# A change to a kernel

A Trainium2 kernel in Tile. Each change is traced through the code before it is run; then its result is given, and at the end why.

## The inputs

From the reference program:

~~~python
kernel_name = 'mk_decoder_preln_d2_seqx_r4_3fa9d4'
~~~

The reference program's inputs, by name, type and shape:

~~~text
x: float32 [32, 100, 256]
ctx_512: float32 [32, 361, 128]
L0_attn_Wq: float32 [16, 256, 64]
L0_attn_Wk: float32 [16, 256, 64]
L0_attn_Wv: float32 [16, 256, 64]
L0_attn_Wo: float32 [16, 64, 256]
L0_attn_bq: float32 [16, 64]
L0_attn_bk: float32 [16, 64]
L0_attn_bv: float32 [16, 64]
L0_attn_bo: float32 [256]
L0_xattn_Wq: float32 [256, 256]
L0_xattn_Wkv: float32 [512, 128]
L0_xattn_Wo: float32 [256, 256]
L0_ffn_gate_w: float32 [256, 8]
L0_ffn_Wg: float32 [8, 256, 704]
L0_ffn_Wu: float32 [8, 256, 704]
L0_ffn_Wd: float32 [8, 704, 256]
L0_ffn_Sg: float32 [256, 352]
L0_ffn_Su: float32 [256, 352]
L0_ffn_Sd: float32 [352, 256]
L1_attn_W1: float32 [256, 768]
L1_attn_b1: float32 [768]
L1_attn_W2: float32 [256, 256]
L1_attn_b2: float32 [256]
L1_xattn_Wq: float32 [256, 1024]
L1_xattn_Wk: float32 [128, 1024]
L1_xattn_Wv: float32 [128, 1024]
L1_xattn_Wo: float32 [1024, 256]
L1_xattn_bo: float32 [256]
L1_ffn_gate_weight: float32 [64, 256]
L1_ffn_e_bias: float32 [64]
L1_ffn_w1: float32 [64, 128, 256]
L1_ffn_w2: float32 [64, 256, 128]
L1_ffn_w3: float32 [64, 128, 256]
L1_ffn_shared_gate: float32 [256, 256]
L1_ffn_shared_up: float32 [256, 256]
L1_ffn_shared_down: float32 [256, 256]
~~~

## The kernel

This version passes the check below. Parts that the changes do not touch are left out, as marked.

~~~python
# ... lines 1 to 3 stand in the diff
from concourse import mybir
from concourse._compat import with_exitstack
from concourse.masks import make_identity
F32 = mybir.dt.float32
I32 = mybir.dt.int32
U32 = mybir.dt.uint32
AF = mybir.ActivationFunctionType
ALU = mybir.AluOpType
AX = mybir.AxisListType
P = 128
NB = 32
T = 100
NT = NB * T
D = 256
NK = D // P
H = 16
L = 361
KC = 121
NKC = 3
LP = KC * NKC
CD = 128
E0, I0, IS0 = 8, 704, 352
E1, F1, FS1 = 64, 128, 256
TOPK, NG, TG, CAP = 8, 8, 4, 256
SCALE1 = 2.5
BLK, BLK_BITS = 256, 8
NBLK = (2 * NT + E0 * (BLK - 1)) // BLK
WROW = NK * 2 * I0 + 6 * D
XROW = D + 1 + E1
RG = 4
# ... lines 34 to 36 left out
class Kernel:
    def __init__(self, ctx, tc, a):
# ... lines 39 to 42 left out
        self.wts = ctx.enter_context(tc.tile_pool(name="wts", bufs=1))
        self.lnp = ctx.enter_context(tc.tile_pool(name="ln", bufs=2))
        self.norms, self.norm_of = {}, {}
# ... lines 46 to 52 left out
    def banks(self, name, **n):
        self.n_banks = n
        return self.tc.tile_pool(name=f"ps{name}", bufs=1, space=bass.MemoryType.PSUM)
    def bank(self, tag):
        if tag not in self.n_banks:
            tag = "t"
        return self.psum.tile([P, 512], F32, tag=tag, name=f"ps_{tag}", bufs=self.n_banks[tag])
    def bank_s(self):
        return self.bank("s")
    def bank_t(self):
        return self.bank("t")
    def bank_m(self):
        return self.bank("m")
    def bank_z(self):
        return self.bank("z")
# ... lines 68 to 72 left out
    def mm(self, out, pairs):
        n = len(pairs)
        for i, (l, r) in enumerate(pairs):
            self.nc.tensor.matmul(out, lhsT=l, rhs=r, start=(i == 0), stop=(i == n - 1))
# ... lines 77 to 80 left out
    def mid(self, ap, n):
        p, f = ap.shape
        return ap.unsqueeze(1).to_broadcast([p, n, f])
    def last(self, ap, n):
        shape = list(ap.shape) + [n]
        return ap.unsqueeze(len(shape) - 1).to_broadcast(shape)
    def tri(self, pool, name, pattern, mult, on, off, base=0):
        t = pool.tile([T, T], F32, tag=name, name=name)
        self.nc.gpsimd.memset(t, on)
        self.nc.gpsimd.affine_select(
            out=t, in_=t, compare_op=ALU.is_ge, fill=off, base=base,
            pattern=[[pattern, T]], channel_multiplier=mult,
        )
        return t
    def norm_stats(self, b, n=8):
        nc, i = self.nc, b % n
        if i == 0:
            self.norm_of[n] = [
                self.lnp.tile([T, n, *k], F32, tag=f"{tag}{n}", name=tag)
                for tag, k in (("st", [6]), ("mv", [2]), ("rstd", []))
            ]
        st, mv, rstd = self.norm_of[n]
        self.norms[b] = mv[:, i, 0:1], rstd[:, i : i + 1]
        nc.vector.bn_stats(st[:, i, :], self.x[:, b, :])
        nc.vector.bn_aggr(mv[:, i, :], st[:, i, :])
        if i == n - 1:
            nc.vector.tensor_scalar_add(rstd, mv[:, :, 1], EPS)
# ... lines 108 to 122 stand in the diff
                )
        return xn
    def norm_turn(self, b, xn, bank):
        pt = bank[:, : NK * 2 * T].rearrange("p (k c) -> p k c", k=NK)
        for k in range(NK):
            for j in range(2):
                self.nc.tensor.transpose(
                    pt[:, k, j * T : (j + 1) * T],
                    xn[:, j, k * P : (k + 1) * P], self.ident[:T, :T],
                )
        self.evac(self.xnT[:, :, b * T : (b + 2) * T], pt)
    def xn_of(self, k, b, n=1):
        return self.xnT[:, k, b * T : (b + n) * T]
    def out_proj(self, b, zT, wo):
        nc = self.nc
        po = self.bank_m()[:T, :D]
        self.mm(po, [(zT[:, c, :], wo[:, c, :]) for c in range(zT.shape[1])])
        nc.vector.tensor_tensor(self.x[:, b, :], po, self.x[:, b, :], ALU.add)
# ... lines 141 to 147 stand in the diff
            wq, wk, wv = (v.rearrange("p (k n) -> p k n", k=NK) for v in (wq, wk, wv))
            wo = wo.rearrange("p (c n) -> p c n", c=8)
            for t, n in ((wq, "wq0"), (wk, "wk0"), (wv, "wv0"), (wo, "wo0")):
                nc.sync.dma_start(t, a[n].rearrange("(k p) n -> p k n", p=P))
            cp = st.enter_context(tc.tile_pool(name="c0a", bufs=1))
            pool = st.enter_context(tc.tile_pool(name="p0a", bufs=2))
# ... lines 154 to 159 left out
            keep = self.tri(cp, "keep", -1, 1, 1.0, 0.0)
            mask = cp.tile([T, T], U32, tag="mask", name="mask")
# ... lines 162 to 173 left out
            def proj(b0, c, ws, out, s):
# ... lines 175 to 182 left out
                for j in range(2):
                    bias = bqk[:, s, c + j : c + j + 1]
# ... lines 185 to 188 left out
            def vals(b, n):
# ... lines 190 to 192 left out
                at = slice(n * 512, (n + 1) * 512)
                self.mm(pm, [(self.xn_of(i, b), wv[:, i, at]) for i in range(NK)])
                nc.vector.tensor_tensor(v[b][:, at], pm, bv[:T, at], ALU.add)
            def scores(n):
                b, g = divmod(n, 2)
                cols = slice((b % 2) * T, (b % 2 + 1) * T)
# ... lines 199 to 216 left out
            def turn(n):
                t = p.pop(n)
                for j in range(2):
                    pt = self.bank_t()[:T, : 4 * T].rearrange("p (c t) -> p c t", c=4)
# ... lines 221 to 224 left out
            def values(n):
                b, g = divmod(n, 2)
                pz = self.bank_z()[:, : 4 * T].rearrange("p (c t) -> p c t", c=4)
                for c in range(4):
                    for j in range(2):
                        at = g * 512 + (2 * c + j) * 64
# ... lines 231 to 236 left out
            def next_norm(b):
                self.norm_turn(b, self.norm_rows(b), self.bank_m())
            with tc.manual_schedule(engines={mybir.EngineType.PE}):
# ... lines 240 to 246 left out
                last = 2 * NB
                for n in range(last + 2):
# ... lines 249 to 256 left out
                    if 0 < n <= last:
# ... lines 258 to 260 left out
                    if 0 < n <= last:
                        values(n - 1)
                    if g:
                        if b > 0:
                            self.out_proj(b - 1, zT.pop(b - 1), wo)
                            self.norm_stats(b - 1)
                    else:
                        i = b % 8
                        if i in (0, 5) and b + 8 < NB + i:
# ... lines 270 to 277 stand in the diff
            self.nc.gpsimd.memset(t[:, L:], 0.0)
        self.n_pe = 0
    def bank_p(self):
        return self.bank("t")
    def xattn_stream(self, lay):
        nc = self.nc
        GS, STEPS = 4, 4
        n_all = NB * STEPS
        e, eT, sums = {}, {}, {}
        def scores(n):
            b, g = divmod(n, STEPS)
# ... lines 289 to 291 left out
            for i in range(GS):
                p = self.bank("s")[:T, :L]
                q, k = lay.qk(b, GS * g + i)
                self.mm(p, [(q, k)])
# ... lines 296 to 306 left out
        def turn(n):
            for i in range(GS):
                pt = self.bank_p()[:KC, : NKC * T].rearrange("p (c t) -> p c t", c=NKC)
# ... lines 310 to 316 left out
        def values(n):
# ... lines 318 to 322 left out
            for i0 in range(0, GS, lay.z_rows):
                for c in range(NKC):
                    for i in range(i0, i0 + lay.z_rows):
                        out, v, first, last = lay.zv(b, GS * g + i, c)
# ... lines 327 to 331 left out
        with self.tc.manual_schedule(engines={mybir.EngineType.PE}):
# ... lines 333 to 342 left out
    def by_row(self, pool, r, n):
        per = r.shape[1] // n
        t = pool.tile([T, n, per, P // per], F32, tag="by_row", name="by_row", bufs=2)
        self.nc.scalar.copy(t, self.last(r.rearrange("t (c h) -> t c h", c=n), P // per))
        return t
    def row_scale(self, pool, by_row):
        nc = self.nc
        n = by_row.shape[1]
        pt = self.bank_p()[:, : n * T].rearrange("p (c t) -> p c t", c=n)
        for c in range(n):
            nc.tensor.transpose(
                pt[:, c, :], by_row[:, c].rearrange("p h d -> p (h d)"), self.ident[:T, :T]
            )
        rT = pool.tile([P, n, T], F32, tag="rT", name="rT", bufs=2)
        nc.scalar.copy(rT, pt)
        return rT
# ... lines 359 to 365 stand in the diff
            wo = w[:, 1024:1536].rearrange("p (c n) -> p c n", c=2)
            def heads(t):
                return t.rearrange("p (h d) -> p h d", h=H)
            xq = a["xq0"].rearrange("(k p) (h e) -> k p h e", p=P, e=32)
            for k in range(NK):
# ... lines 371 to 377 left out
            cp = st.enter_context(tc.tile_pool(name="c0x", bufs=1))
            pool = st.enter_context(tc.tile_pool(name="p0x", bufs=2))
            self.rows = self.wts.tile([P, 8192], F32, tag="wA", name="wAn")[:T, :].rearrange(
# ... lines 381 to 383 left out
            nc.gpsimd.iota(row[:, 0:1], pattern=[[0, 1]], base=0, channel_multiplier=1)
            nc.vector.tensor_single_scalar(row[:, 1:2], row[:, 0:1], 31, op=ALU.bitwise_and)
            nc.vector.tensor_single_scalar(row[:, 0:1], row[:, 0:1], 16, op=ALU.bitwise_and)
            at = cp.tile([P, 2], F32, tag="at", name="at")
            nc.vector.tensor_copy(at, row)
# ... lines 389 to 391 left out
            nc.vector.tensor_single_scalar(own[:, 0:1], at[:, 0:1], 0.0, op=ALU.is_equal)
            nc.vector.tensor_single_scalar(own[:, 1:2], at[:, 0:1], 16.0, op=ALU.is_equal)
            nc.vector.tensor_scalar_mul(quarter, own, 0.25)
            nc.vector.tensor_single_scalar(one[:, 0:1], at[:, 1:2], 16.0, op=ALU.is_equal)
            nc.vector.tensor_single_scalar(one[:, 1:2], at[:, 1:2], 0.0, op=ALU.is_equal)
            ones = cp.tile([KC, 2, 32], F32, tag="ones", name="ones")
            nc.gpsimd.memset(ones, 0.0)
            for j in range(2):
                nc.gpsimd.memset(ones[:, j, 16 * j : 16 * j + 16], 1.0)
# ... lines 401 to 408 stand in the diff
                nc.sync.dma_start(ctx[b], a["ctxT"][:, b, :])
            def queries(b0, c):
                if c == 0:
                    q[b0 // 4] = pool.tile([P, 2, 2, 4 * T], F32, tag="qT", name="qT")
                pm = self.bank_t()[:, : 4 * T]
                self.mm(pm, [(wq[:, k, c * P : (c + 1) * P], self.xn_of(k, b0, 4)) for k in range(NK)])
                t = q[b0 // 4]
                for j in range(2):
                    nc.scalar.activation(t[:, c, j, :], pm, AF.Copy, scale=quarter[:, j : j + 1])
            def keys(b, c):
                pm = self.bank_t()[:, :L]
                self.mm(pm, [(wk[:, c * P : (c + 1) * P], ctx[b][:, :L])])
                t = ks[b % 3]
                for j in range(2):
                    nc.scalar.activation(
                        t[:, c, j, :L], pm, AF.Identity, bias=one[:, j : j + 1], scale=own[:, j : j + 1]
                    )
            def vals(b, c0, n):
# ... lines 427 to 435 left out
            def rows_of(r):
                return slice(32 * r, 32 * r + 32)
            def scores(M, j):
                b, c = divmod(M, 2)
                cols = slice((b % 4) * T, (b % 4 + 1) * T)
                ps = [self.bank("r")[:T, :L] for _ in range(4)]
                for r in range(4):
                    self.mm(ps[r], [(q[b // 4][rows_of(r), c, j, cols], ks[b % 3][rows_of(r), c, j, :L])])
                m = ms[M % 3]
# ... lines 445 to 447 left out
            def maxima(M):
                b, c = divmod(M, 2)
                cols = slice((b % 4) * T, (b % 4 + 1) * T)
                pt = self.bank_t()[:, : 2 * T].rearrange("p (j t) -> p j t", j=2)
# ... lines 452 to 458 stand in the diff
                for i in range(NKC):
                    for r in range(4):
                        self.mm(ps[r][:, i * T : (i + 1) * T], [(
                            ks[b % 3][rows_of(r), c, j, i * KC : (i + 1) * KC], q2[M][rows_of(r), j, :]
                        )])
                t = e[M, j] = pool.tile([KC, 4, NKC, T], F32, tag="e", name="e", bufs=5)
                for r in range(4):
                    nc.scalar.activation(t[:, r], ps[r].rearrange("p (c t) -> p c t", c=NKC), AF.Exp)
                n = L - 2 * KC
                s = es[M, j] = pool.tile([KC, 4, T], F32, tag="es", name="es", bufs=4)
                nc.gpsimd.tensor_tensor(s, t[:, :, 0, :], t[:, :, 1, :], ALU.add)
                nc.gpsimd.tensor_tensor(s[:n], s[:n], t[:n, :, 2, :], ALU.add)
            def values(M):
                b, c = divmod(M, 2)
                pz = self.bank_t()[:, : 2 * T].rearrange("p (s t) -> p s t", s=2)
                for j in range(2):
                    t = e.pop((M, j))
                    for i in range(NKC):
                        for r in range(4):
                            nc.tensor.matmul(
                                pz[rows_of(r), 0, :], lhsT=vs[b % 3][:, i, 8 * c + 2 * r + j, :],
                                rhs=t[:, r, i, :], start=(j == 0 and i == 0), stop=(j == 1 and i == NKC - 1),
                            )
                for j in range(2):
                    t = es.pop((M, j))
                    for r in range(4):
                        nc.tensor.matmul(
                            pz[rows_of(r), 1, :], lhsT=ones[:, j, :], rhs=t[:, r, :],
# ... lines 487 to 490 left out
                nc.vector.reciprocal(zs[:, 1, :], zs[:, 1, :])
                if c == 0:
                    zT[b] = pool.tile([P, 2, T], F32, tag="zT", name="zT")
                nc.gpsimd.tensor_tensor(zT[b][:, c, :], zs[:, 0, :], zs[:, 1, :], ALU.mult)
            def out(b):
                po = self.bank_t()[:T, :D]
# ... lines 497 to 506 stand in the diff
                    k0, k1 = (lambda: keys(b + 1, 0)), (lambda: keys(b + 1, 1))
                    v0, v1 = (lambda: vals(b + 1, 0, 2)), (lambda: vals(b + 1, 2, 1))
# ... lines 509 to 520 stand in the diff
                for c in range(2):
                    queries(0, c)
                for c in range(2):
                    keys(0, c)
                vals(0, 0, 2)
                vals(0, 2, 1)
                last = 2 * NB
                for M in range(last + 2):
                    b, c = divmod(M, 2)
                    if c == 0:
                        if b + 2 < NB:
                            load(b + 2)
# ... lines 533 to 538 stand in the diff
                        if j and M > 1:
                            values(M - 2)
                        if ex[3 * c + 2 * j]:
                            ex[3 * c + 2 * j]()
                        if 0 < M <= last:
# ... lines 544 to 552 stand in the diff
        wq = w[:, :2048].rearrange("p (k n) -> p k n", k=NK)
        wk, wv = w[:, 2048:3072], w[:, 3072:4096]
        wo = w[:, 4096:6144].rearrange("p (c n) -> p c n", c=8)
# ... lines 556 to 559 left out
        self.w1x = wq, wk, wv, wo
    def l1_xattn(self):
        nc, tc, a = self.nc, self.tc, self.a
# ... lines 563 to 569 stand in the diff
                self.expert_weights(i, self.we0.tile([P, 2, 768], F32, tag=f"we{i}", name=f"we{i}"))
            self.expert_weights(2, self.pairs_of(self.wa1, 6144, 1)[0])
            wb = self.wts.tile([P, 3584], F32, tag="wB", name="wBx")
            self.probs([wb[:T, i * LP : (i + 1) * LP] for i in range(8)])
            pool = st.enter_context(tc.tile_pool(name="p1x", bufs=2))
            me = self
            class Lay:
# ... lines 577 to 583 left out
                def queries(s, b0, c):
                    if c == 0:
                        s.q[b0 // 2] = pool.tile([P, 8, 2 * T], F32, tag="qT", name="qT")
                    pm = me.bank_p()[:, : 4 * T].rearrange("p (c t) -> p c t", c=2)
                    for j in range(2):
                        me.mm(pm[:, j, :], [
                            (wq[:, k, (c + j) * P : (c + j + 1) * P], me.xn_of(k, b0, 2))
                            for k in range(NK)
                        ])
                    nc.vector.tensor_scalar_mul(s.q[b0 // 2][:, c : c + 2, :], pm, 0.125)
# ... lines 594 to 607 left out
                def qk(s, b, h):
                    rows = slice(64 * (h % 2), 64 * (h % 2) + 64)
                    at = slice((b % 2) * T, (b % 2 + 1) * T)
# ... lines 611 to 623 left out
                def between(s, n, sums):
                    b, g = divmod(n, 4)
                    part, of = {3: (0, b), 1: (1, b - 1)}.get(g, (0, -1))
# ... lines 627 to 656 left out
    def l1_attn_weights(self):
# ... lines 658 to 662 left out
        for t, n in ((wk, "wk1"), (wq, "wq1")):
            src = a[n].rearrange("(k p) (h e) -> k p h e", p=P, e=32)
            for k in range(NK):
# ... lines 666 to 677 left out
        rows = []
        for i, n in enumerate(("bv1", "bo1", "xbo1")):
            rows.append(w[:, 2056 + i * D : 2056 + (i + 1) * D])
            nc.sync.dma_start(rows[i], a[n].partition_broadcast(P))
        self.w1a = wk, wq, wv, wo, b, *rows
# ... lines 683 to 689 stand in the diff
            keep = self.tri(cp, "keepT", 1, -1, 1.0, 0.0)
            row = cp.tile([P, 2], I32, tag="row", name="row")
            nc.gpsimd.iota(row[:, 0:1], pattern=[[0, 1]], base=0, channel_multiplier=1)
            nc.vector.tensor_single_scalar(row[:, 1:2], row[:, 0:1], 16, op=ALU.bitwise_and)
            at = cp.tile([P, 1], F32, tag="at", name="at")
            nc.vector.tensor_copy(at, row[:, 1:2])
            own = cp.tile([P, 2], F32, tag="own", name="own")
            nc.vector.tensor_single_scalar(own[:, 0:1], at, 0.0, op=ALU.is_equal)
            nc.vector.tensor_single_scalar(own[:, 1:2], at, 16.0, op=ALU.is_equal)
            bias = cp.tile([P, 3, 2], F32, tag="bias", name="bias")
            for j in range(2):
                nc.vector.tensor_scalar(bias[:, j, :], bqk[:, 0, :], own[:, j : j + 1], None, ALU.mult)
            nc.vector.tensor_copy(bias[:, 2, :], bqk[:, 2, :])
            vs = [cp.tile([T, H, 32], F32, tag=f"v{i}", name=f"v{i}") for i in range(3)]
            for v in vs:
                nc.gpsimd.memset(v, 0.0)
            q, k, s, zT, later = {}, {}, {}, {}, []
# ... lines 707 to 739 left out
            def scores(b):
                cols = slice((b % 4) * T, (b % 4 + 1) * T)
# ... lines 742 to 767 left out
            def next_norm(b, eng):
                xn = pool.tile([T, 2, D], F32, tag="xn", name="xnx")
                for j in range(2):
                    self.norm_row(b + j, xn[:, j, :], eng)
                for j in range(2):
                    nc.gpsimd.tensor_tensor(self.x[:, b + j, :], self.x[:, b + j, :], xbo[:T, :], ALU.add)
                return lambda: self.norm_turn(b, xn, self.bank_m())
# ... lines 775 to 815 left out
    def glu(self, pool, b0, wg, wu, wd, chunks, add):
        nc = self.nc
        n = len(chunks)
        hT = pool.tile([P, n, 4 * T], F32, tag="hT", name="hT")
        for i, (c0, c) in enumerate(chunks):
            pg, pu = self.bank_s()[:c, : 4 * T], self.bank_t()[:c, : 4 * T]
            for p, ws in ((pg, wg), (pu, wu)):
                self.mm(p, [(ws[:, k, c0 : c0 + c], self.xn_of(k, b0, 4)) for k in range(NK)])
            g = pool.tile([P, 4 * T], F32, tag="g", name="g", bufs=3)
            nc.scalar.activation(g[:c, :], pg, AF.Silu)
            nc.vector.tensor_tensor(hT[:c, i, :], pu, g[:c, :], ALU.mult)
        for b in range(b0, b0 + 4):
            pd = self.bank_m()[:T, :D]
            at = slice((b - b0) * T, (b - b0 + 1) * T)
            self.mm(pd, [(hT[:c, i, at], wd[:c, i, :]) for i, (_, c) in enumerate(chunks)])
            add(b, pd)
    def stage_weights(self):
        nc, a = self.nc, self.a
        dram = self.ctx.enter_context(
            self.tc.tile_pool(name="dram0", bufs=1, space=bass.MemoryType.DRAM)
# ... lines 836 to 839 left out
        with self.tc.tile_pool(name="zero", bufs=1) as zp:
# ... lines 841 to 845 left out
        for e in range(E0):
            row = self.w_d[e * P : (e + 1) * P, :]
            for k in range(NK):
                for j, n in enumerate(("wg0", "wu0")):
# ... lines 850 to 855 left out
            o = 2 * NK * I0
# ... lines 857 to 860 left out
                nc.sync.dma_start(row[64 * j : 64 * j + 64, o + 5 * D :], src[640:, :])
    def l0_ffn(self):
        nc, tc, a = self.nc, self.tc, self.a
# ... lines 864 to 874 stand in the diff
            sd = w[:, 2 * NK * IS0 : 2 * NK * IS0 + 3 * D].rearrange("p (c n) -> p c n", c=3)
            nc.sync.dma_start(sg, a["sg0"].rearrange("(k p) i -> p k i", p=P))
            nc.sync.dma_start(su, a["su0"].rearrange("(k p) i -> p k i", p=P))
# ... lines 878 to 885 stand in the diff
                    in_=xn[:, b, :], in_offset=None,
                    bounds_check=NBLK * BLK - 1, oob_is_err=True,
# ... lines 888 to 899 stand in the diff
            slot1 = self.wa1.bitcast(I32)[:T, o : o + 2 * NB].rearrange("t (b k) -> t b k", k=2)
            pr21 = self.wa1[:T, o + 2 * NB : o + 4 * NB].rearrange("t (k b) -> t k b", k=2)
            nc.vector.tensor_copy(slot1, slot)
            nc.vector.tensor_copy(pr21, pr2)
            self.picked0 = slot1, pr21
            hs = [cp.tile([P, 6, BLK], F32, tag=f"h{i}", name=f"h{i}") for i in range(2)]
            for h in hs:
                nc.gpsimd.memset(h[64:, 5, :], 0.0)
            for j in range(NBLK):
                self.block0(pool, j, wid, hs[j % 2], sent)
    def gather0(self, pool, b):
        nc = self.nc
        slot, pr2 = self.picked0
        for k in range(2):
            y = pool.tile([T, D], F32, tag="yk", name="yk", bufs=8)
            nc.gpsimd.indirect_dma_start(
                out=y, out_offset=None, in_=self.y_d[:, :],
                in_offset=bass.IndirectOffsetOnAxis(ap=slot[:, b, k : k + 1], axis=0),
# ... lines 918 to 922 left out
    def block0(self, pool, j, wid, h, sent):
# ... lines 924 to 931 left out
        got = nc.sync.dma_start(
# ... lines 933 to 940 left out
        pt = self.bank_t().rearrange("p (k s) -> p k s", k=NK)
# ... lines 942 to 948 left out
        for c in range(6):
            ps = self.bank_s()
            if c < 5:
# ... lines 952 to 958 left out
                nc.vector.tensor_tensor(h[:, c, :], ps[:, BLK:], g, ALU.mult)
            else:
                self.mm(ps[:, :BLK], [
                    (w[:, k * 2 * I0 + 1280 : (k + 1) * 2 * I0], xT[:, k, :]) for k in range(NK)
                ])
                u = pool.tile([64, BLK], F32, tag="u", name="u")
                nc.vector.tensor_copy(u, ps[64:, :BLK])
                g = pool.tile([P, BLK], F32, tag="g", name="g", bufs=3)
                nc.scalar.activation(g[:64, :], ps[:64, :BLK], AF.Silu)
                nc.vector.tensor_tensor(h[:64, 5, :], u, g[:64, :], ALU.mult)
        py = self.bank_m()
        o = 2 * NK * I0
        for s in range(2):
            self.mm(py[:, s * D : (s + 1) * D], [
                (h[:, c, s * P : (s + 1) * P], w[:, o + c * D : o + (c + 1) * D]) for c in range(6)
            ])
        y = pool.tile([P, 2, D], F32, tag="y", name="y")
        self.evac(y, py.rearrange("p (s d) -> p s d", s=2))
# ... lines 977 to 1029 stand in the diff
        nc.vector.tensor_copy(blocks, count)
        nc.vector.tensor_copy(ends[0], blocks)
        i, n = 0, 1
        while n < E0:
            nc.vector.tensor_copy(ends[1 - i][:, :n], ends[i][:, :n])
            nc.vector.tensor_tensor(ends[1 - i][:, n:], ends[i][:, n:], ends[i][:, :-n], ALU.add)
            i, n = 1 - i, 2 * n
        ends = ends[i]
# ... lines 1038 to 1048 stand in the diff
            nc.vector.tensor_tensor(hot[k], hot[k], pos, ALU.mult)
            nc.vector.tensor_reduce(slots[:, :, k], hot[k], AX.X, ALU.add)
        nc.vector.tensor_copy(slot, slots)
        jo = cp.tile([P, NBLK], F32, tag="jo", name="jo")
        nc.gpsimd.iota(jo, pattern=[[1, NBLK]], base=0, channel_multiplier=0,
                       allow_small_or_imprecise_dtypes=True)
        past = cp.tile([P, NBLK, E0], F32, tag="past", name="past")
        nc.vector.tensor_tensor(past, self.last(jo, E0), self.mid(ends, NBLK), ALU.is_ge)
        widf = cp.tile([P, NBLK], F32, tag="widf", name="widf")
        nc.vector.tensor_reduce(widf, past, AX.X, ALU.add)
        nc.vector.tensor_scalar(widf, widf, float(E0 - 1), float(P), ALU.min, ALU.mult)
        row = cp.tile([P, 1], F32, tag="row", name="row")
        nc.gpsimd.iota(row, pattern=[[0, 1]], base=0, channel_multiplier=1,
                       allow_small_or_imprecise_dtypes=True)
        nc.vector.tensor_scalar(widf, widf, row[:, 0:1], None, ALU.add)
        wid = cp.tile([P, NBLK], I32, tag="wid", name="wid")
        nc.vector.tensor_copy(wid, widf)
        return slot, pr2, wid
    def fill_places(self):
        nc = self.nc
        dram = self.ctx.enter_context(
            self.tc.tile_pool(name="dram1", bufs=1, space=bass.MemoryType.DRAM)
# ... lines 1071 to 1073 left out
        with self.tc.tile_pool(name="fill", bufs=1) as cp:
# ... lines 1075 to 1085 left out
    def route_begin(self):
        nc = self.nc
        rp = self.rp = self.ctx.enter_context(self.tc.tile_pool(name="route", bufs=1))
        gw = self.gw1 = rp.tile([P, NK, E1], F32, tag="gw", name="gw")
# ... lines 1090 to 1092 left out
        self.ones1 = rp.tile([T, T], F32, tag="ones", name="ones")
        nc.gpsimd.memset(self.ones1, 1.0)
        self.place1 = rp.tile([T, E1], F32, tag="place1", name="place1")
        nc.gpsimd.iota(self.place1, pattern=[[CAP, E1]], base=1, channel_multiplier=0,
                       allow_small_or_imprecise_dtypes=True)
        self.tok = rp.tile([T, NB], I32, tag="tok", name="tok")
        nc.gpsimd.iota(self.tok, pattern=[[T, NB]], base=0, channel_multiplier=1)
        self.acc = rp.tile([T, RG + 1, E1], F32, tag="acc", name="acc")
# ... lines 1101 to 1103 left out
    def route(self, b0, G):
        nc, tc, rp = self.nc, self.tc, self.rp
        def t3(name, *shape, dt=F32):
            return rp.tile([T, RG, *shape], dt, tag=name, name=name)[:, :G]
# ... lines 1108 to 1110 left out
            xr = self.lnp.tile([T, 2, XROW], F32, tag="xn", name="xr2")
# ... lines 1112 to 1119 left out
        pr = self.bank_t()[:T, : G * E1].rearrange("p (b e) -> p b e", b=G)
# ... lines 1121 to 1144 left out
        gs = m1.rearrange("p (b g) -> p b g", b=G)
        top, gm = t3("top", 8), t3("gm", NG)
# ... lines 1147 to 1167 left out
        sel = tmp
        nc.vector.tensor_scalar(sel, eq, LOW, None, ALU.is_equal)
        acc = self.acc
# ... lines 1171 to 1184 left out
        pp = self.bank_t()[:T, : G * E1].rearrange("p (b e) -> p b e", b=G)
# ... lines 1186 to 1192 left out
        none, slot = t3("none", 8), rp.tile([T, RG, 8], I32, tag="slot", name="slot", bufs=2)[:, :G]
# ... lines 1194 to 1210 left out
    def tick(self, after):
        self.after = after
        send = True
        for r in list(self.routes):
            if r[1] == SEND:
                if not send:
                    continue
                send = False
            r[1] = next(r[0], None)
            if r[1] is None:
                self.routes.remove(r)
    def depend(self, got, others, reason):
        for i in others:
            self.tc.add_manual_dep(
                got.ins, i.name,
                mybir.DependencyInfo(mybir.DependencyClass.Sync, mybir.DependencyReason.DATA),
                reason=reason,
            )
    def l1_ffn(self):
        nc, tc, a = self.nc, self.tc, self.a
        x = self.x
        with ExitStack() as st:
# ... lines 1233 to 1249 left out
            with tc.tile_pool(name="s1f", bufs=2) as sp, tc.manual_schedule(engines={mybir.EngineType.PE}):
                hT = {}
                def hidden(b0):
                    h = hT[b0] = sp.tile([P, 2, 4 * T], F32, tag="hT", name="hT")
                    for i in range(2):
                        pg, pu = self.bank_s()[:, : 4 * T], self.bank_t()[:, : 4 * T]
                        for p, ws in ((pg, wg), (pu, wu)):
                            self.mm(p, [(ws[:, k, i * P : (i + 1) * P], self.xn_of(k, b0, 4)) for k in range(NK)])
                        g = sp.tile([P, 4 * T], F32, tag="g", name="g")
                        nc.scalar.activation(g, pg, AF.Silu)
                        self.tick(nc.vector.tensor_tensor(h[:, i, :], pu, g, ALU.mult))
                def down(b0):
                    h = hT.pop(b0)
                    for b in range(b0, b0 + 4):
                        pd = self.bank_m()[:T, :D]
                        at = slice((b - b0) * T, (b - b0 + 1) * T)
                        self.mm(pd, [(h[:, i, at], wd[:, i, :]) for i in range(2)])
                        self.tick(nc.vector.tensor_tensor(x[:, b, :], pd, x[:, b, :], ALU.add))
                    got = nc.sync.dma_start(sum0[:, b0 : b0 + 4, :], x[:, b0 : b0 + 4, :])
                    stored.append(got.ins)
# ... lines 1270 to 1299 left out
            for r in range(0, R, 5):
                at = slice(r, r + 5)
                for i in range(2):
                    got = nc.sync.dma_start(ends[i][:, at, :], sums[i][:, at, :])
# ... lines 1304 to 1314 left out
    def expert_rows(self, pool, e, xes):
        xes[e] = pool.tile([P, 2, XROW], F32, tag="xe", name="xe", bufs=8)
        got = self.nc.sync.dma_start(
# ... lines 1318 to 1320 left out
    def expert_turn(self, pool, e, xes, xTs):
        nc = self.nc
        pt = self.bank_t().rearrange("p (k s) -> p k s", k=NK)
# ... lines 1324 to 1343 left out
    def expert_add(self, pool, e, we, xes, hTs, added):
        nc, tc = self.nc, self.tc
        xe, hT = xes.pop(e), hTs.pop(e)
        py = self.bank_m()
# ... lines 1348 to 1352 left out
        for s in range(2):
            nc.vector.tensor_scalar(
                y[:, s, :], py[:, s * D : (s + 1) * D], xe[:, s, D + 1 + e : D + 2 + e], None, ALU.mult
            )
        for s in range(2):
            got = nc.gpsimd.indirect_dma_start(
# ... lines 1359 to 1361 left out
                bounds_check=NT - 1, oob_is_err=False, compute_op=ALU.add,
            )
            tc.declare_no_dep(got.ins, group=f"y{e}", reason="other rows")
            tc.add_to_no_dep_group(f"y{e}", got.ins)
            self.depend(got, added.get(e % 2, []), "the sums before")
            now.append(got.ins)
        added[e % 2] = now
@with_exitstack
# ... lines 1370 to 1377 stand in the diff
def _laid_out(i):
    import numpy as np
    def t(a, *axes):
        return np.ascontiguousarray(np.asarray(a).transpose(*axes))
    def heads32(a):
        a = np.asarray(a)
        out = np.zeros(a.shape[:-1] + (H, 32), a.dtype)
        out[..., :16] = a.reshape(a.shape[:-1] + (H, 16))
        return out.reshape(a.shape[:-1] + (H * 32,))
# ... lines 1387 to 1390 left out
    ctx[:, :, :L] = i["ctx_512"].transpose(2, 0, 1)
# ... lines 1392 to 1454 left out
~~~

## The check

Each version is built for the chip and then run in the instruction-level simulator with its race detector on. The run must end, and the outputs must be finite and agree with the reference within bounds. A version can fail by a data race, a semaphore race, a deadlock, NaN or inf, wrong values, a read of memory that it has not written, or a refusal by the build. The simulator fills memory that was never written with NaN and refuses most reads of bytes that still belong to an earlier tile. Tile gives a tile its slot at its first write; tiles of one tag take their slots in the order in which the code first writes them, while other ready work may be reordered; a deadlock over slots is found when the kernel is built. The race detector takes semaphore waits and drains, with what follows from them, as order. Queue order serves between TensorE's matmuls and transposes, except in the row-tile case below; on another engine it does not order a compute instruction's write after an earlier compute instruction's read, whatever the distance. It also counts as data races, when nothing orders them, two engines on one PSUM bank and 32-partition quadrant, reads included; two matmuls from different row tiles of one tiling mode into one bank and quadrant; and two Pool instructions in which different Q7 cores both read or both write the same 16 partitions, the cores being counted from each operand's start partition. A wait on an engine's compute instruction covers its earlier compute instructions. Most reads of SBUF or PSUM bytes last written under another tensor's name are refused, padding included.

## Change 1, to the kernel above

~~~diff
--- before.py
+++ after.py
@@ -1,3 +1,4 @@
+from collections import deque
 from contextlib import ExitStack
 import concourse.bass as bass
 import concourse.tile as tile
@@ -108,15 +109,17 @@
             nc.scalar.activation(rstd, rstd, AF.Sqrt)
             nc.vector.reciprocal(rstd, rstd)
     def norm_row(self, b, out, eng):
-        eng.tensor_scalar(out, self.x[:, b, :], *self.norms[b], ALU.subtract, ALU.mult)
-    def norm_rows(self, b, bias=None, rows=None, eng=None):
+        return eng.tensor_scalar(out, self.x[:, b, :], *self.norms[b], ALU.subtract, ALU.mult)
+    def norm_rows(self, b, bias=None, rows=None, after=None):
         nc = self.nc
         if rows is not None:
             xn = rows[:, b : b + 2, :]
         else:
             xn = self.lnp.tile([T, 2, XROW], F32, tag="xn", name="xn")[:, :, :D]
         for j in range(2):
-            self.norm_row(b + j, xn[:, j, :], eng or nc.vector)
+            got = self.norm_row(b + j, xn[:, j, :], nc.vector)
+            if after is not None:
+                self.depend(got, [after.ins], "behind the work of its step")
             if bias is not None:
                 nc.gpsimd.tensor_tensor(
                     self.x[:, b + j, :], self.x[:, b + j, :], bias[:T, :], ALU.add
@@ -141,7 +144,7 @@
     def l0_attn(self):
         nc, tc, a = self.nc, self.tc, self.a
         with ExitStack() as st:
-            self.psum = st.enter_context(self.banks("l0a", s=2, t=2, z=1, m=3))
+            self.psum = st.enter_context(self.banks("l0a", t=8))
             wp = self.wts
             w = wp.tile([P, 8192], F32, tag="wA", name="wA0")
             wq, wk, wv, wo = (w[:, i * 2048 : (i + 1) * 2048] for i in range(4))
@@ -270,8 +273,6 @@
                             norm4(b - i + 8 + 4 * (i > 0))
                         if 0 < i < 5 and b > 8:
                             next_norm(b - i - 8 + 2 * (i - 1))
-                for b in range(NB - 8, NB, 2):
-                    next_norm(b)
     def probs(self, tiles):
         self.pe = tiles
         for t in self.pe:
@@ -359,7 +360,7 @@
     def l0_xattn(self):
         nc, tc, a = self.nc, self.tc, self.a
         with ExitStack() as st:
-            self.psum = st.enter_context(self.banks("l0x", r=6, t=2))
+            self.psum = st.enter_context(self.banks("l0x", t=8))
             w = self.wts.tile([P, 3584], F32, tag="wB", name="wB0")
             wq = w[:, :512].rearrange("p (k n) -> p k n", k=NK)
             wk, wv = w[:, 512:768], w[:, 768:1024]
@@ -401,8 +402,11 @@
             vs = [cp.tile([KC, NKC, H, 32], F32, tag=f"v{i}", name=f"v{i}") for i in range(3)]
             ks = [cp.tile([P, 2, 2, LP], F32, tag=f"k{i}", name=f"k{i}") for i in range(3)]
             ms = [cp.tile([T, 2, P], F32, tag=f"m{i}", name=f"m{i}") for i in range(3)]
-            for t in vs + ks + ms:
+            for t in vs + ms:
                 nc.gpsimd.memset(t, 0.0)
+            for t in ks:
+                nc.gpsimd.memset(t[:, :, :, L:], 0.0)
+            later = deque()
             ctx, q, q2, e, es, zT = {}, {}, {}, {}, {}, {}
             def load(b):
                 ctx[b] = pool.tile([CD, LP], F32, tag="cT", name="cT", bufs=3)
@@ -452,7 +456,7 @@
                 for j in range(2):
                     nc.tensor.transpose(pt[:, j, :], ms[M % 3][:, j, :], self.ident[:T, :T])
                 q2[M] = pool.tile([P, 2, T], F32, tag="q2", name="q2")
-                nc.vector.tensor_tensor(q2[M], pt, q[b // 4][:, c, :, cols], ALU.add)
+                self.after = nc.vector.tensor_tensor(q2[M], pt, q[b // 4][:, c, :, cols], ALU.add)
             def turned(M, j):
                 b, c = divmod(M, 2)
                 ps = [self.bank("r")[:KC, : NKC * T] for _ in range(4)]
@@ -497,10 +501,16 @@
                 z = zT.pop(b)
                 self.mm(po, [(z[:, c, :], wo[:, c, :]) for c in range(2)])
                 nc.vector.tensor_tensor(self.x[:, b, :], po, self.x[:, b, :], ALU.add)
-                self.norm_stats(b)
-            def normed(b, eng):
-                xn = self.norm_rows(b, rows=self.rows, eng=eng)
-                return lambda: self.norm_turn(b, xn, self.bank_t())
+                self.norm_stats(b, 8 if b < NB - 8 else 4 if b < NB - 4 else 2)
+            def normed(b):
+                xn = self.norm_rows(b, rows=self.rows, after=self.after)
+                later.append(lambda: self.norm_turn(b, xn, self.bank_t()))
+                later.append(lambda: self.gates0(b))
+                if b % 8 == 6:
+                    later.append(lambda: self.counts0(b - 6))
+            def normed_before(b):
+                xn = self.norm_rows(b, after=self.after)
+                later.append(lambda: self.norm_turn(b, xn, self.bank_t()))
             def extras(b):
                 k0, k1, v0, v1, o, x = [None] * 6
                 if b + 1 < NB:
@@ -509,12 +519,14 @@
                 if b > 1:
                     o = lambda: out(b - 2)
                 b0, i = b // 4 * 4, b % 4
-                if i < 2:
-                    if b0 + 4 < NB:
-                        x = lambda: queries(b0 + 4, i)
-                elif b >= 10:
-                    x = normed((b - 8) // 8 * 8 + (b % 8 // 4) * 4 + (i - 2) * 2, nc.gpsimd)
+                if i < 2 and b0 + 4 < NB:
+                    x = lambda: queries(b0 + 4, i)
                 return k0, v0, o, k1, v1, x
+            norms = {2 * b: (normed_before, NB - 8 + 2 * i) for i, b in enumerate((2, 3, 6, 7))}
+            for b in range(10, NB):
+                if b % 4 > 1:
+                    norms[2 * b] = normed, (b - 8) // 8 * 8 + (b % 8 // 4) * 4 + (b % 4 - 2) * 2
+            norms.update({2 * NB - 3: (normed, NB - 8), 2 * NB - 1: (normed, NB - 6), 2 * NB: (normed, NB - 4)})
             with tc.manual_schedule(engines={mybir.EngineType.PE}):
                 load(0)
                 load(1)
@@ -533,6 +545,9 @@
                         ex = extras(b)
                     if 0 < M <= last:
                         maxima(M - 1)
+                    if M in norms:
+                        f, pair = norms[M]
+                        f(pair)
                     for j in range(2):
                         if M < last:
                             scores(M, j)
@@ -544,9 +559,13 @@
                             turned(M - 1, j)
                         if j == 0 and ex[3 * c + 1]:
                             ex[3 * c + 1]()
+                    if M not in norms or len(later) > 3:
+                        for _ in range(1 + (len(later) > 3)):
+                            if later:
+                                later.popleft()()
                 out(NB - 1)
-                for b in range(NB - 8, NB, 2):
-                    normed(b, nc.vector)()
+                while later:
+                    later.popleft()()
     def l1_xattn_weights(self):
         nc, a = self.nc, self.a
         w = self.wa1 = self.wts.tile([P, 8192], F32, tag="wA", name="wA1")
@@ -563,7 +582,7 @@
         self.route_begin()
         self.we0 = self.ctx.enter_context(tc.tile_pool(name="we0", bufs=1))
         with ExitStack() as st:
-            self.psum = st.enter_context(self.banks("l1x", s=4, t=3, z=1))
+            self.psum = st.enter_context(self.banks("l1x", t=7, z=1))
             wq, wk, wv, wo = self.w1x
             self.we = {}
             for i in range(2):
@@ -683,7 +702,7 @@
     def l1_attn(self):
         nc, tc, a = self.nc, self.tc, self.a
         with ExitStack() as st:
-            self.psum = st.enter_context(self.banks("l1a", s=4, z=1, m=3))
+            self.psum = st.enter_context(self.banks("l1a", t=8))
             wk, wq, wv, wo, bqk, bv, bo, xbo = self.w1a
             cp = st.enter_context(tc.tile_pool(name="c1a", bufs=1))
             pool = st.enter_context(tc.tile_pool(name="p1a", bufs=2))
@@ -864,11 +883,9 @@
         x = self.x
         schunks = [(c, min(P, IS0 - c)) for c in range(0, IS0, P)]
         with ExitStack() as st:
-            self.psum = st.enter_context(self.banks("l0f", s=3, t=2, m=2, z=1))
+            self.psum = st.enter_context(self.banks("l0f", t=8))
             cp = st.enter_context(tc.tile_pool(name="c0f", bufs=1))
             pool = st.enter_context(tc.tile_pool(name="p0f", bufs=2))
-            gw = cp.tile([P, NK, E0], F32, tag="gw", name="gw")
-            nc.sync.dma_start(gw, a["gate0"].rearrange("(k p) n -> p k n", p=P))
             w = self.wts.tile([P, 3584], F32, tag="wB", name="wBs")
             sg = w[:, : NK * IS0].rearrange("p (k n) -> p k n", k=NK)
             su = w[:, NK * IS0 : 2 * NK * IS0].rearrange("p (k n) -> p k n", k=NK)
@@ -878,8 +895,9 @@
             nc.sync.dma_start(sd[:, :2, :], a["sd0"][:256, :].rearrange("(c p) n -> p c n", p=P))
             nc.sync.dma_start(sd[: IS0 - 256, 2, :], a["sd0"][256:, :])
             xn = self.rows
-            slot, pr2, wid = self.route0(cp, gw)
-            def scatter(b, k):
+            sent = []
+            def scatter(after):
+                b, k = divmod(len(sent), 2)
                 got = nc.gpsimd.indirect_dma_start(
                     out=self.xe_d[:, :],
                     out_offset=bass.IndirectOffsetOnAxis(ap=slot[:, b, k : k + 1], axis=0),
@@ -888,12 +906,45 @@
                 )
                 tc.declare_no_dep(got.ins, group="xe", reason="other rows")
                 tc.add_to_no_dep_group("xe", got.ins)
-                return got.ins
-            sent = [scatter(b, k) for b in range(NB) for k in range(2)]
-            def plain(b, pd):
-                nc.vector.tensor_tensor(x[:, b, :], pd, x[:, b, :], ALU.add)
-            for b0 in range(0, NB, 4):
-                self.glu(pool, b0, sg, su, sd, schunks, plain)
+                self.depend(got, [after.ins], "not faster than the work beside it")
+                sent.append(got.ins)
+            hT, ticks = {}, []
+            def tick(after):
+                ticks.append(after)
+                while len(sent) < 2 * NB and len(sent) * N_TICKS < 2 * NB * len(ticks):
+                    scatter(after)
+            def hidden(b0):
+                h = hT[b0] = pool.tile([P, 3, 4 * T], F32, tag="hT", name="hT")
+                done = []
+                for i, (c0, c) in enumerate(schunks):
+                    pg, pu = self.bank_t()[:c, : 4 * T], self.bank_t()[:c, : 4 * T]
+                    for p, ws in ((pg, sg), (pu, su)):
+                        self.mm(p, [(ws[:, k, c0 : c0 + c], self.xn_of(k, b0, 4)) for k in range(NK)])
+                    g = pool.tile([P, 4 * T], F32, tag="gs", name="gs")
+                    nc.scalar.activation(g[:c, :], pg, AF.Silu)
+                    done.append(nc.vector.tensor_tensor(h[:c, i, :], pu, g[:c, :], ALU.mult))
+                return done
+            def down(b0):
+                h = hT.pop(b0)
+                for b in range(b0, b0 + 4):
+                    pd = self.bank_t()[:T, :D]
+                    at = slice((b - b0) * T, (b - b0 + 1) * T)
+                    self.mm(pd, [(h[:c, i, at], sd[:c, i, :]) for i, (_, c) in enumerate(schunks)])
+                    tick(nc.vector.tensor_tensor(x[:, b, :], pd, x[:, b, :], ALU.add))
+            N_TICKS = NB + 3 * (NB // 4 - 2)
+            with tc.manual_schedule(engines={mybir.EngineType.PE}):
+                rows = self.norm_rows(NB - 2, rows=xn)
+                hidden(0)
+                self.norm_turn(NB - 2, rows, self.bank_t())
+                hidden(4)
+                self.gates0(NB - 2)
+                self.counts0(NB - 8)
+                slot, pr2, wid = self.route0(cp)
+                for b0 in range(0, NB, 4):
+                    down(b0)
+                    if b0 + 8 < NB:
+                        for got in hidden(b0 + 8):
+                            tick(got)
             self.l1_attn_weights()
             self.l1_xattn_weights()
             o = 6144 + 1536
@@ -977,53 +1028,68 @@
         nc.sync.dma_start(
             self.y_d[j * BLK : (j + 1) * BLK, :].rearrange("(s p) d -> p s d", p=P), y
         )
-    def route0(self, cp, gw):
+    def route0_begin(self, cp):
+        nc = self.nc
+        def t3(name, *shape):
+            return cp.tile([T, NB, *shape], F32, tag=name, name=name)
+        self.gw0 = cp.tile([P, NK, E0], F32, tag="gw", name="gw")
+        nc.sync.dma_start(self.gw0, self.a["gate0"].rearrange("(k p) n -> p k n", p=P))
+        self.io0 = cp.tile([T, E0], F32, tag="io", name="io")
+        nc.gpsimd.iota(self.io0, pattern=[[1, E0]], base=0, channel_multiplier=0,
+                       allow_small_or_imprecise_dtypes=True)
+        self.before0 = self.tri(cp, "before", 1, -1, 1.0, 0.0, base=-1)
+        self.ones0 = cp.tile([T, P], F32, tag="ones", name="ones")
+        nc.gpsimd.memset(self.ones0, 1.0)
+        self.lg0, self.sel0, self.pos0 = t3("lg", E0), t3("sel", E0), t3("pos", E0)
+        self.hot0 = [t3(f"hot{k}", E0) for k in range(2)]
+        self.pr0 = cp.tile([T, 2, NB], F32, tag="pr2", name="pr2")
+        self.acc0 = cp.tile([T, NB + 1, E0], F32, tag="acc", name="acc")
+        nc.gpsimd.memset(self.acc0[:, 0, :], 0.0)
+        self.top0 = t3("top", 8)
+        self.pick0 = cp
+    def gates0(self, b):
+        nc = self.nc
+        at = slice(b, b + 2)
+        pr = self.bank_t()[:T, : 2 * E0].rearrange("p (b e) -> p b e", b=2)
+        for j in range(2):
+            self.mm(pr[:, j, :], [(self.xn_of(k, b + j), self.gw0[:, k, :]) for k in range(NK)])
+        lg, top = self.lg0, self.top0
+        nc.vector.tensor_copy(lg[:, at, :], pr)
+        ti = self.pick0.tile([T, 2, 8], U32, tag="ti", name="ti", bufs=2)
+        tf = self.pick0.tile([T, 2, 2], F32, tag="tf", name="tf", bufs=2)
+        for j in range(2):
+            nc.vector.max(top[:, b + j, :], lg[:, b + j, :])
+            nc.vector.max_index(ti[:, j, :], top[:, b + j, :], lg[:, b + j, :])
+        nc.vector.tensor_copy(tf, ti[:, :, 0:2])
+        for k in range(2):
+            nc.vector.tensor_tensor(
+                self.hot0[k][:, at, :], self.mid(self.io0, 2), self.last(tf[:, :, k], E0), ALU.is_equal
+            )
+        nc.vector.tensor_tensor(self.sel0[:, at, :], self.hot0[0][:, at, :], self.hot0[1][:, at, :], ALU.add)
+        for i in range(b, b + 2):
+            nc.vector.tensor_tensor(
+                self.acc0[:, i + 1, :], self.acc0[:, i, :], self.sel0[:, i, :], ALU.add
+            )
+    def counts0(self, b):
+        nc = self.nc
+        at = slice(b, b + 8)
+        pp = self.bank_t()[:T, : 8 * E0].rearrange("p (b e) -> p b e", b=8)
+        self.mm(pp, [(self.before0, self.sel0[:, at, :]), (self.ones0[:, :T], self.acc0[:, at, :])])
+        nc.vector.tensor_copy(self.pos0[:, at, :], pp)
+        p0, p1 = (self.pr0[:, k, at] for k in range(2))
+        nc.vector.tensor_tensor(p1, self.top0[:, at, 1], self.top0[:, at, 0], ALU.subtract)
+        nc.scalar.activation(p1, p1, AF.Exp)
+        nc.vector.tensor_scalar_add(p0, p1, 1.0)
+        nc.vector.reciprocal(p0, p0)
+        nc.vector.tensor_tensor(p1, p1, p0, ALU.mult)
+    def route0(self, cp):
         nc = self.nc
         def t3(name, *shape, dt=F32):
             return cp.tile([T, NB, *shape], dt, tag=name, name=name)
-        pr = self.bank_z()[:T, : NB * E0].rearrange("p (b e) -> p b e", b=NB)
-        for b in range(NB):
-            self.mm(pr[:, b, :], [(self.xn_of(k, b), gw[:, k, :]) for k in range(NK)])
-        lg = t3("lg", E0)
-        nc.vector.tensor_copy(lg, pr)
-        top, ti, tf = t3("top", 8), t3("ti", 8, dt=U32), t3("tf", 2)
-        for b in range(NB):
-            nc.vector.max(top[:, b, :], lg[:, b, :])
-            nc.vector.max_index(ti[:, b, :], top[:, b, :], lg[:, b, :])
-        nc.vector.tensor_copy(tf, ti[:, :, 0:2])
-        pr2 = cp.tile([T, 2, NB], F32, tag="pr2", name="pr2")
-        nc.vector.tensor_tensor(pr2[:, 1, :], top[:, :, 1], top[:, :, 0], ALU.subtract)
-        nc.scalar.activation(pr2[:, 1, :], pr2[:, 1, :], AF.Exp)
-        nc.vector.tensor_scalar_add(pr2[:, 0, :], pr2[:, 1, :], 1.0)
-        nc.vector.reciprocal(pr2[:, 0, :], pr2[:, 0, :])
-        nc.vector.tensor_tensor(pr2[:, 1, :], pr2[:, 1, :], pr2[:, 0, :], ALU.mult)
-        io = cp.tile([T, E0], F32, tag="io", name="io")
-        nc.gpsimd.iota(io, pattern=[[1, E0]], base=0, channel_multiplier=0,
-                       allow_small_or_imprecise_dtypes=True)
-        hot = [t3(f"hot{k}", E0) for k in range(2)]
-        for k in range(2):
-            nc.vector.tensor_tensor(
-                hot[k], self.mid(io, NB), self.last(tf[:, :, k], E0), ALU.is_equal
-            )
-        sel = t3("sel", E0)
-        nc.vector.tensor_tensor(sel, hot[0], hot[1], ALU.add)
-        before = self.tri(cp, "before", 1, -1, 1.0, 0.0, base=-1)
-        ones = cp.tile([T, P], F32, tag="ones", name="ones")
-        nc.gpsimd.memset(ones, 1.0)
-        flat = sel.rearrange("t b e -> t (b e)")
-        pp, pa = self.bank_m(), self.bank_t()
-        self.mm(pp[:T, : NB * E0], [(before, flat)])
-        self.mm(pa[:, : NB * E0], [(ones, flat)])
-        run = [cp.tile([P, NB, E0], F32, tag=f"run{i}", name=f"run{i}") for i in range(2)]
-        nc.vector.tensor_copy(run[0], pa[:, : NB * E0].rearrange("p (b e) -> p b e", b=NB))
-        i, n = 0, 1
-        while n < NB:
-            nc.vector.tensor_copy(run[1 - i][:, :n, :], run[i][:, :n, :])
-            nc.vector.tensor_tensor(run[1 - i][:, n:, :], run[i][:, n:, :], run[i][:, :-n, :], ALU.add)
-            i, n = 1 - i, 2 * n
-        run = run[i]
+        run = self.bank_t()[:, :E0]
+        self.mm(run, [(self.ones0, self.acc0[:, NB, :])])
         count = cp.tile([P, E0], I32, tag="count", name="count")
-        nc.vector.tensor_scalar(count, run[:, NB - 1, :], float(BLK - 1), None, ALU.add)
+        nc.vector.tensor_scalar(count, run, float(BLK - 1), None, ALU.add)
         nc.vector.tensor_single_scalar(count, count, BLK_BITS, op=ALU.arith_shift_right)
         ends = [cp.tile([P, E0], F32, tag=f"ends{i}", name=f"ends{i}") for i in range(2)]
         blocks = cp.tile([P, E0], F32, tag="blocks", name="blocks")
@@ -1038,11 +1104,8 @@
         first = cp.tile([P, E0], F32, tag="first", name="first")
         nc.vector.tensor_tensor(first, ends, blocks, ALU.subtract)
         nc.vector.tensor_scalar_mul(first, first, float(BLK))
-        pos = t3("pos", E0)
-        nc.vector.tensor_tensor(
-            pos, pp[:T, : NB * E0].rearrange("p (b e) -> p b e", b=NB), self.mid(first[:T, :], NB), ALU.add
-        )
-        nc.vector.tensor_tensor(pos[:, 1:, :], pos[:, 1:, :], run[:T, :-1, :], ALU.add)
+        pos, hot, pr2 = self.pos0, self.hot0, self.pr0
+        nc.vector.tensor_tensor(pos, pos, self.mid(first[:T, :], NB), ALU.add)
         slot = t3("slot", 2, dt=I32)
         slots = t3("slots", 2)
         for k in range(2):
@@ -1370,8 +1433,10 @@
 def decoder_kernel(ctx: ExitStack, tc: tile.TileContext, a):
     k = Kernel(ctx, tc, a)
     k.l0_attn()
-    k.l0_xattn()
-    k.l0_ffn()
+    with tc.tile_pool(name="r0", bufs=1) as cp:
+        k.route0_begin(cp)
+        k.l0_xattn()
+        k.l0_ffn()
     k.l1_attn()
     k.l1_xattn()
     k.l1_ffn()
~~~

### Trace

1. The diff, hunk by hunk.
- Import of `deque`.
- `norm_row` returns its instruction; `norm_rows` takes `after` in place of `eng` and adds a Sync dependency.
- `l0_attn`: banks become `t=8`; the closing `next_norm` over blocks 24 to 30 is removed.
- `l0_xattn`: `t=8`; `ks` is cleared only in columns 361 to 362; a queue `later` is added.
- `maxima` stores `self.after`; `out` groups statistics by 8, 4 or 2; `normed` and `normed_before` queue their PE work; a dict `norms` and queue pops enter the M loop.
- `l1x` gets `t=7, z=1`; `l1a` and `l0f` get `t=8`.
- `l0_ffn`: scatters are paced by ticks, `glu` is unrolled into `hidden`/`down`, and the last pair's norm, gates and counts come first.
- `route0` is split into `route0_begin`, `gates0`, `counts0` and `route0`, with running counts in `acc0`.
- `decoder_kernel` opens pool `r0` around `l0_xattn` and `l0_ffn`.

2. Banks. `bank` has `if tag not in self.n_banks: tag = "t"`, so "r", "s", "m" and "z" fall to `t` with 8 slots (7 plus `z` in l1x). That is 8 banks of 2 KiB, all of PSUM. Does a slot's release hang on later PE work? In l0x `scores(M, j)` takes 4, freed by readers on other engines; `turned` takes 4, freed by the Exp; `values` and `out` take 1 each. In the printed lines no evacuation needs a later matmul. Different row tiles r = 0..3 write separate `ps[r]`, so two row tiles do not share a live bank. This closes for the printed parts; the end of `scores` is left out.

3. `ks`. Who writes columns 0 to 360? `keys` writes `t[:, c, j, :L]` on all 128 partitions for c, j in 0..1. `turned` reads `i * KC : (i + 1) * KC`, up to 363, and the memset of `L:` covers 361 and 362. Before the first scores, `keys(0, 0)` and `keys(0, 1)` run. Every byte has a writer.

4. `normed_before`. The dict gives M = 4, 6, 12, 14 for pairs 24, 26, 28, 30. `self.after` is set by `maxima(M - 1)` just above, so it exists at M = 4. Statistics are those of attention group 24..31, in the second `st8`/`mv8`/`rstd8` slot. That slot is wanted again by `norm_stats(8)` in `out(8)` at M = 20, after M = 14. `x[:, 24]` changes only in `out(24)` at M = 52. The turns run at M = 5, 7, 13, 15, while `queries(24, ·)` comes at b = 20. In order.

5. Statistics for the second norms. `out(b - 2)` runs at M = 2b, j = 1. Pair 0 at M = 20 needs `out(7)` at M = 18: present. Pair 24 at M = 61 needs group 24..27, finished by `out(27)` at M = 58. Pair 28 at M = 64 needs `out(29)` at M = 62. Pair 30 comes in `l0_ffn`, after `out(31)`. No statistic is read early.

6. Order of the second norms. The formula is `(b - 8) // 8 * 8 + (b % 8 // 4) * 4 + (b % 4 - 2) * 2`.
- b = 10: 0, at M = 20. b = 11: 2, at M = 22.
- b = 14: 4, at M = 28. b = 15: 6, at M = 30.
- b = 26: 16 (M = 52). b = 27: 18 (M = 54).
- b = 30: 16 + 4 + 0 = 20 (M = 60). b = 31: 22 (M = 62).
- The update adds 61: 24, 63: 26, 64: 28.

By M the order is therefore 20, 24, 22, 26, 28. Pair 24 stands before pair 22.

7. Does the order matter for `gates0`? Its last lines are `self.acc0[:, i + 1, :], self.acc0[:, i, :], self.sel0[:, i, :]`. For b = 24 the first trip reads `acc0[:, 24, :]`. The only writer of that row is `gates0(22)` at i = 23. `route0_begin` clears only `self.acc0[:, 0, :]`.

8. Could the queue repair the order? It is first in, first out, so it is run by hand.
- M = 52: [t16, g16]. M = 53 pops t16.
- M = 54: [g16, t18, g18], length 3, in `norms`, no pop. M = 55, 56, 57 pop all three.
- M = 60: [t20, g20], no pop.
- M = 61: [t20, g20, t24, g24], length 4 > 3, so two pops: t20, g20.
- M = 62: `normed(22)` appends t22, g22 and, as 22 % 8 = 6, counts0(16). The queue is [t24, g24, t22, g22, c16], length 5, so two pops: t24, g24.

`gates0(24)` is thus issued at M = 62, and `gates0(22)` only at M = 63 (length 3 + 2 = 5, pops t22 and g22).

9. Does anything hold the add of i = 24 until row 24 is written? Tile derives dependencies from accesses already traced. The write of `acc0[:, 24, :]` is traced later, so it becomes a write after that read. The read comes first on any schedule. For an ordinary pair, say 8, the previous pair 6 has already run its gates at that point, so row 8 is there. Only pair 24 breaks the chain.

10. What lies in the bytes of row 24? `acc0` is one [T, 33, 8] tile of `r0`, opened after the attention pools close. Its slot begins at the memset of row 0; rows 1 to 24 come from `gates0(0)` on, but row 24 itself is still without a write under this name. The bytes are either never written or left by an earlier pool's tile. Both are a bad read.

11. The rest, briefly. `counts0(16)` reads rows 16 to 23, which are written by then. `gates0(26)` reads row 26, written by `gates0(24)`, and would carry on the bad count. In `l0_ffn`, `N_TICKS` is 32 + 3·6 = 50; ticks are 32 from `down` and 18 from `hidden(8..28)`, also 50, and at 50 `len(sent) * 50 < 64 * 50` holds until 64 are sent. `sent` is full before `block0`. `slot` is bound before the first tick. `max_index` writes `ti` with 8 columns, of which 2 are copied. `pos0`, `sel0` and `pr0` are filled for all four groups of 8.

12. Weighing. The bank merge and the space growth show no failure in printed lines. The read of `acc0[:, 24, :]` at M = 62, ahead of its only writer at M = 63, is certain on every schedule. The forecast is that the simulator stops at this read, as memory not written under this tile, before wrong counts or NaN reach an output.

Verdict before the run: it reads memory that it has not written, or goes out of bounds (chance of passing: 3 in 100).

### Result

The version read memory that it had not written, or went out of bounds.

~~~text
RuntimeError: Attempt to read data for sbuf tensor acc_5558 (id: 509) accessed memory that's potentially conflicting with
  - s0_106 (line 166, id: 15)
~~~

## Trying a fix

Steps 6 to 10 found it: acc_5558 (id 509) is `acc0`, and row 24, unwritten under that name, still holds bytes of s0_106 (line 166, id 15), evidently an earlier tile. A repair can queue pair 22 ahead of pair 24; other pairs already ascend.

~~~diff
--- before.py
+++ after.py
@@ -527,5 +527,5 @@
                 if b % 4 > 1:
                     norms[2 * b] = normed, (b - 8) // 8 * 8 + (b % 8 // 4) * 4 + (b % 4 - 2) * 2
-            norms.update({2 * NB - 3: (normed, NB - 8), 2 * NB - 1: (normed, NB - 6), 2 * NB: (normed, NB - 4)})
+            norms.update({2 * NB - 3 + i: (normed, NB - 10 + 2 * i) for i in range(4)})
             with tc.manual_schedule(engines={mybir.EngineType.PE}):
                 load(0)
~~~

M = 61 to 64 now take pairs 22, 24, 26, 28. The queue issues `gates0(22)` at M = 62 and `gates0(24)` at M = 64, so row 24 has its writer first; `counts0(16)` follows at M = 63. Statistics exist: `out(23)` at M = 50, `out(27)` at M = 58. The queue peaks at five entries and no tile is added. The remaining risk is a race or wrong value beyond the first stop, in gates or paced scatters. Chance of passing: 82 in 100.

The patched version passed the check.

The run confirms that the reordered queue removes the refused read and that the check finds no second fault behind it; the patched version was not run on a chip. The patch cures the fault: row 24 gets its writer first, without an added wait or clear. It keeps the whole change, and only moves pair 22 a step earlier and pair 24 a step later. The printed lines show no other place to mend.

## Why change 1 failed

The deciding rule is the code's own prefix chain: each row of `acc0` past row 0 is the previous row plus one block's `sel0`, so the gates must be traced in ascending block order. Before the change `route0` filled `sel` for all blocks and only then summed over them, so the order of the norms could not matter.

A chip would be harmed (not run): leftover bytes would enter the counts from row 25 on, and with them the positions and the block ends of the routing.

The trace in hindsight. The forecast was right, and by the real cause. Steps 6 to 8 decided it, and the recount agrees.

Step 10 is false in "rows 1 to 24 come from `gates0(0)` on": at that read only rows 1 to 22 of these are written, since `gates0(20)` ends with row 22 and `gates0(22)` writes 23 and 24. The finding does not depend on it. Step 4 is loose in placing `queries(24, ·)` at b = 20: `x = lambda: queries(b0 + 4, i)` gives `queries(24, 0)` at b = 20 and `queries(24, 1)` at b = 21, and its order still holds.

The result settles step 10's open choice in favour of an earlier tile's bytes. Step 2 rested partly on left-out lines; the patched version, with the same bank merge, passed.

To carry over. When per-block work is put on a queue at hand-chosen steps and each block extends a running sum, list the blocks in the order they leave the queue and check that each row read has its writer before it.
